# A change to a kernel

A Trainium2 kernel in Tile for eight cores. Each change is traced through the code before it is run; then its result is given, and at the end why.

## The inputs

From the reference program:

~~~python
kernel_name = 'mk_seq_postln_d1_jaxref_r4_67778f'
~~~

The reference program's inputs, by name, type and shape, before any split over the cores:

~~~text
L0_attn_x: bfloat16 [8, 512, 256]
L0_attn_Wqkv: bfloat16 [256, 768]
L0_attn_Wo: bfloat16 [256, 256]
L0_attn_bo: bfloat16 [256]
L0_ffn_ln1_w: bfloat16 [256]
L0_ffn_ln1_b: bfloat16 [256]
L0_ffn_w_qkv: bfloat16 [256, 768]
L0_ffn_w_proj: bfloat16 [256, 256]
L0_ffn_ln2_w: bfloat16 [256]
L0_ffn_ln2_b: bfloat16 [256]
L0_ffn_gate_w: bfloat16 [256, 8]
L0_ffn_gate_b: bfloat16 [8]
L0_ffn_w1: bfloat16 [8, 256, 1024]
L0_ffn_w2: bfloat16 [8, 1024, 256]
~~~

## The kernel

This version passes the check below.

~~~python
import math
import numpy as np
import concourse.bass as bass
from concourse import mybir
from concourse.kernels.custom_comms.mesh import tile_mesh_allgather_device
A = mybir.ActivationFunctionType
ALU = mybir.AluOpType
AX = mybir.AxisListType
BF = mybir.dt.bfloat16
FP = mybir.dt.float16
F32 = mybir.dt.float32
I32 = mybir.dt.int32
U16 = mybir.dt.uint16
T, D, H, HD, E, HID = 512, 256, 16, 16, 8, 1024
NT = T // 128
PAD = 8192
CORES = ("core_a", "core_b", "hbm")
def input_shard_spec():
    return {"L0_attn_x": (CORES, None, None)}
def _tables():
    half = HD // 2
    inv = 1.0 / 10000.0 ** (np.arange(half, dtype=np.float32) / np.float32(half))
    ang = np.arange(T, dtype=np.float32)[None, :] * inv[:, None]
    c, s = np.cos(ang), np.sin(ang)
    ct = np.concatenate([c, c], 0)
    st = np.concatenate([-s, s], 0)
    return np.tile(ct, (8, 1)).astype(np.float32), np.tile(st, (8, 1)).astype(np.float32)
def kernel(tc, ins, outs):
    nc = tc.nc
    ct_np, st_np = _tables()
    p = np.arange(128)
    blk = (p[:, None] // 16 == p[None, :] // 16).astype(np.float32)
    tri = (p[:, None] < p[None, :]).astype(np.float32)
    eye = np.eye(128, dtype=np.float32)
    mask = np.stack([(p // 16) % 2 == 0, (p // 16) % 2 == 1], 1).astype(np.float32)
    cst = np.concatenate([ct_np, st_np], 1)
    rope_d = nc.inline_tensor(cst.astype(mybir.dt.np(BF)), name="rope_d")
    mats_d = nc.inline_tensor(np.concatenate([eye, blk, tri], 1).astype(mybir.dt.np(BF)), name="mats_d")
    eyef_d = nc.inline_tensor(np.concatenate([eye, mask, p[:, None], p[:, None] // 16 == np.arange(8)[None, :], np.tile(2.0 * np.arange(8) * T / 2 + PAD / 2 - 1, (128, 1)), (p[:, None] % 16 == p[None, :] % 16) * 2.0], 1).astype(np.float32), name="eyef_d")
    iot = np.arange(T, dtype=np.float32)
    iota_d = nc.inline_tensor(np.tile(iot, (128, 1)).astype(np.float16), name="iota_d")
    eyeh_d = nc.inline_tensor(eye.astype(np.float16), name="eyeh_d")
    with tc.sbuf_pool(name="w", bufs=1) as wp, tc.sbuf_pool(name="a", bufs=1) as ap, tc.sbuf_pool(name="r", bufs=3) as rp:
        x = wp.tile([128, NT, D], BF, name="x")
        nc.sync.dma_start(out=x[:], in_=ins["L0_attn_x"][0].rearrange("(t p) d -> p t d", p=128))
        mats = wp.tile([128, 3, 128], BF, name="mats")
        nc.scalar.dma_start(out=mats[:], in_=mats_d[:].rearrange("p (a b) -> p a b", a=3))
        identb, blkones, trib = mats[:, 0, :], mats[:, 1, :], mats[:, 2, :]
        wqkv = wp.tile([128, 2, 3 * D], BF, name="wqkv")
        nc.sync.dma_start(out=wqkv[:], in_=ins["L0_attn_Wqkv"][:, :].rearrange("(k p) n -> p k n", p=128))
        rope = wp.tile([128, 2, T], BF, name="rope")
        nc.scalar.dma_start(out=rope[:], in_=rope_d[:].rearrange("p (a b) -> p a b", a=2))
        eyef = wp.tile([128, 147 + 128], F32, name="eyef")
        nc.scalar.dma_start(out=eyef[:], in_=eyef_d[:])
        identf = eyef[:, 0:128]
        eoff = eyef[:, 139:147]
        lmod = eyef[:, 147:275]
        eyeh = wp.tile([128, 128], FP, name="eyeh")
        nc.scalar.dma_start(out=eyeh[:], in_=eyeh_d[:])
        wo = wp.tile([128, 2, D], BF, name="wo")
        nc.sync.dma_start(out=wo[:], in_=ins["L0_attn_Wo"][:, :].rearrange("(k p) n -> p k n", p=128))
        bo = wp.tile([1, D], BF, name="bo")
        nc.sync.dma_start(out=bo[:], in_=ins["L0_attn_bo"][:].rearrange("(o n) -> o n", o=1))
        wqkv2 = wp.tile([128, 2, 3 * D], BF, name="wqkv2")
        nc.sync.dma_start(out=wqkv2[:], in_=ins["L0_ffn_w_qkv"][:, :].rearrange("(k p) n -> p k n", p=128))
        wpj = wp.tile([128, 2, D], BF, name="wpj")
        nc.sync.dma_start(out=wpj[:], in_=ins["L0_ffn_w_proj"][:, :].rearrange("(k p) n -> p k n", p=128))
        lnb = wp.tile([128, 4, 2], BF, name="lnb")
        for i, n in enumerate(("ln1_w", "ln1_b", "ln2_w", "ln2_b")):
            nc.gpsimd.dma_start(out=lnb[:, i, :], in_=ins["L0_ffn_" + n][:].rearrange("(k p) -> p k", p=128), allow_slow_non_contiguous=True) if False else None
        lnrow = wp.tile([8, 128], BF, name="lnrow")
        for i, n in enumerate(("ln1_w", "ln1_b", "ln2_w", "ln2_b")):
            nc.sync.dma_start(out=lnrow[2 * i:2 * i + 2, :], in_=ins["L0_ffn_" + n][:].rearrange("(k p) -> k p", p=128))
        gw = wp.tile([128, 2, E], BF, name="gw")
        nc.sync.dma_start(out=gw[:], in_=ins["L0_ffn_gate_w"][:, :].rearrange("(k p) n -> p k n", p=128))
        gb = wp.tile([1, E], BF, name="gb")
        nc.sync.dma_start(out=gb[:], in_=ins["L0_ffn_gate_b"][:].rearrange("(o n) -> o n", o=1))
        iota = wp.tile([128, T], FP, name="iota")
        nc.sync.dma_start(out=iota[:], in_=iota_d[:])
        w1 = wp.tile([128, E, 2, HID], BF, name="w1")
        w2 = wp.tile([128, E, 8, D], BF, name="w2")
        for e in range(E):
            nc.sync.dma_start(out=w1[:, e], in_=ins["L0_ffn_w1"][e].rearrange("(k p) h -> p k h", p=128))
            nc.sync.dma_start(out=w2[:, e], in_=ins["L0_ffn_w2"][e].rearrange("(k p) h -> p k h", p=128))
        nc.scalar.preload_act_table_set("natural_log_exp_and_others")
        onesr = wp.tile([1, 128], BF, name="onesr")
        nc.vector.memset(onesr[:], 1.0)
        onesb = wp.tile([128, 128], BF, name="onesb")
        nc.vector.memset(onesb[:], 1.0)
        onesh = wp.tile([128, 128], FP, name="onesh")
        nc.vector.memset(onesh[:], 1.0)
        onesf = wp.tile([1, 128], F32, name="onesf")
        nc.vector.memset(onesf[:], 1.0)
        EPS = 1e-5
        eps = wp.tile([128, 3], F32, name="eps")
        nc.vector.memset(eps[:, 0:1], 1e-6)
        nc.vector.memset(eps[:, 1:2], EPS)
        nc.vector.memset(eps[:, 2:3], EPS * EPS)
        vaug1 = wp.tile([128, NT, H, 17], BF, name="vaug1")
        nc.gpsimd.memset(vaug1[:], 1.0)
        vaug2 = wp.tile([128, NT, H, 17], FP, name="vaug2")
        nc.gpsimd.memset(vaug2[:], 1.0)
        wsw = wp.tile([128, 2, 32, 2, 8], BF, name="wsw")
        wv4 = wqkv[:, :, 0:512].rearrange("p k (h c i) -> p k h c i", c=2, i=8)
        for k in range(2):
            nc.vector.tensor_copy(wsw[:, k, :, 0, :], wv4[:, k, :, 1, :])
            nc.vector.tensor_copy(wsw[:, k, :, 1, :], wv4[:, k, :, 0, :])
        wsw2 = wsw[:].rearrange("p k h c i -> p k (h c i)")
        rsum = ap.tile([128, 2, NT, H], F32, name="rsum")
        def attention(psp, pmp, KT, QT, V, O, ai):
            for m in range(2):
                for par in range(2):
                    P = []
                    for kt in range(NT):
                        P.append(atp.tile([128, 4, T], BF, tag="P", name="P", bufs=8))
                        for u in range(2):
                            s = psp.tile([128, 2, T], F32, tag="s", name="s")
                            for j in range(2):
                                g = 2 * u + j
                                r = slice(32 * g, 32 * g + 32)
                                nc.tensor.matmul(s[:, j, :], KT[m][r, kt * 128:(kt + 1) * 128], QT[m][par][r, :], start=True, stop=True)
                            nc.scalar.activation(P[kt][:, 2 * u:2 * u + 2, :], s[:], A.Exp, scale=0.25)
                    av = pmp.tile([128, NT, 4, 17], F32, tag="m", name="av")
                    for t in range(NT):
                        for g in range(4):
                            h = m * 8 + 2 * g + par
                            for kt in range(NT):
                                nc.tensor.matmul(av[:, t, g, :], P[kt][:, g, t * 128:(t + 1) * 128], V[:, kt, h, :], start=(kt == 0), stop=(kt == NT - 1))
                    den = rsum[:, ai].rearrange("p t (m g c) -> p t m g c", m=2, c=2)[:, :, m, :, par]
                    nc.vector.tensor_copy(den, av[:, :, :, 16])
                    rec = rp.tile([128, NT, 4], F32, tag="rec", name="rec")
                    nc.vector.reciprocal(rec[:], den)
                    Ov = O[:].rearrange("p t (m g c i) -> p t m g c i", m=2, c=2, i=16)
                    for t in range(NT):
                        nc.vector.tensor_tensor(Ov[:, t, m, :, par, :], av[:, t, :, 0:16], rec[:, t, :].unsqueeze(2).to_broadcast([128, 4, 16]), ALU.mult)
        def ln_rs(mv, scale, eps_ap, name):
            l = rp.tile([128, 1], F32, tag="lnl", name="lnl")
            nc.scalar.activation(l[:], mv[:, 1:2], A.Ln, bias=eps_ap, scale=scale)
            r = rp.tile([128, 1], F32, tag=name, name=name)
            nc.scalar.activation(r[:], l[:], A.Exp, scale=-0.5)
            return r
        def stats(src):
            st = rp.tile([128, 6], F32, tag="st", name="st")
            nc.vector.bn_stats(st[:], src)
            mv = rp.tile([128, 2], F32, tag="mv", name="mv")
            nc.vector.bn_aggr(mv[:], st[:])
            return mv
        def norm(out, src, mv, r):
            nc.vector.tensor_scalar(out, src, mv[:, 0:1], r[:], ALU.subtract, ALU.mult)
        at_cm = tc.sbuf_pool(name="at", bufs=1)
        atp = at_cm.__enter__()
        x1 = atp.tile([128, NT, D], F32, name="x1")
        x2 = ap.tile([128, NT, D], F32, name="x2")
        x3 = ap.tile([128, NT, D], F32, name="x3")
        z2 = ap.tile([128, NT, D], F32, name="z2")
        z2h = ap.tile([128, NT, D], BF, name="z2h")
        lnc = ap.tile([128, 8], F32, name="lnc")
        hT = atp.tile([128, 2, T], FP, name="hT")
        with tc.psum_pool(name="ps", bufs=3) as psp, tc.psum_pool(name="pm", bufs=2) as pmp:
            def misc(shape, dt=F32):
                return pmp.tile(shape, dt, tag="m", name="m")
            xT = atp.tile([128, 2, T], BF, name="xT")
            for k in range(2):
                m_ = misc([128, NT, 128], BF)
                for t in range(NT):
                    nc.tensor.transpose(m_[:, t, :], x[:, t, k * 128:(k + 1) * 128], identb)
                nc.vector.tensor_copy(xT[:, k, :], m_[:].rearrange("p a b -> p (a b)"))
            m_ = misc([128, 8], BF)
            nc.tensor.transpose(m_[:], lnrow[:], mats[0:8, 0, 0:8])
            nc.vector.tensor_copy(lnc[:], m_[:])
            KT, QT = [], []
            for m in range(2):
                for s_ in range(2):
                    off = (1 - s_) * 256 + m * 128
                    ps = psp.tile([128, 2, T], F32, tag="s", name="s")
                    for k in range(2):
                        nc.tensor.matmul(ps[:, 0, :], wqkv[:, k, off:off + 128], xT[:, k, :], start=(k == 0), stop=(k == 1))
                    for k in range(2):
                        nc.tensor.matmul(ps[:, 1, :], wsw2[:, k, off:off + 128], xT[:, k, :], start=(k == 0), stop=(k == 1))
                    tt = rp.tile([128, 2, T], BF, tag="tt", name="tt")
                    nc.vector.tensor_tensor(tt[:], ps[:], rope[:], ALU.mult)
                    q = rp.tile([128, T], BF, tag="q", name="q")
                    nc.vector.tensor_tensor(q[:], tt[:, 0, :], tt[:, 1, :], ALU.add)
                    sq = rp.tile([128, T], BF, tag="sq", name="sq")
                    nc.vector.tensor_tensor(sq[:], q[:], q[:], ALU.mult)
                    ms = misc([128, T])
                    nc.tensor.matmul(ms[:], blkones, sq[:], start=True, stop=True)
                    l = rp.tile([128, T], F32, tag="l", name="l")
                    nc.scalar.activation(l[:], ms[:], A.Ln, bias=eps[:, 0:1])
                    rr = rp.tile([128, T], BF, tag="rr", name="rr")
                    nc.scalar.activation(rr[:], l[:], A.Exp, scale=-0.5)
                    if s_ == 0:
                        kt_ = atp.tile([128, T], BF, name=f"k1_{m}")
                        nc.vector.tensor_tensor(kt_[:], q[:], rr[:], ALU.mult)
                        KT.append(kt_)
                    else:
                        qq = []
                        for par in range(2):
                            q_ = atp.tile([128, T], BF, name=f"q1_{m}{par}")
                            nc.vector.scalar_tensor_tensor(q_[:], q[:], eyef[:, 128 + par:129 + par], rr[:], ALU.mult, ALU.mult)
                            qq.append(q_)
                        QT.append(qq)
                if m == 0:
                    for t in range(NT):
                        mv_ = misc([128, D])
                        for k in range(2):
                            nc.tensor.matmul(mv_[:], xT[:, k, t * 128:(t + 1) * 128], wqkv[:, k, 512:768], start=(k == 0), stop=(k == 1))
                        nc.vector.tensor_copy(vaug1[:, t, :, 0:16], mv_[:].rearrange("p (h i) -> p h i", h=H))
            O1 = atp.tile([128, NT, D], BF, name="O1")
            attention(psp, pmp, KT, QT, vaug1, O1, 0)
            for t in range(NT):
                mo = misc([128, 2, 128], BF)
                for k in range(2):
                    nc.tensor.transpose(mo[:, k, :], O1[:, t, k * 128:(k + 1) * 128], identb)
                oT = rp.tile([128, 2, 128], BF, tag="oT", name="oT")
                nc.vector.tensor_copy(oT[:], mo[:])
                u = misc([128, D])
                for k in range(2):
                    nc.tensor.matmul(u[:], oT[:, k, :], wo[:, k, :], start=(k == 0), stop=False)
                nc.tensor.matmul(u[:], identb, x[:, t, :], start=False, stop=False)
                nc.tensor.matmul(u[:], onesr[:], bo[:], start=False, stop=True)
                mv = stats(u[:])
                r1 = ln_rs(mv, 1.0, eps[:, 1:2], "r1")
                r2 = ln_rs(mv, 1.0 + EPS, eps[:, 2:3], "r2")
                norm(x1[:, t, :], u[:], mv, r1)
                z = rp.tile([128, D], FP, tag="z", name="z")
                norm(z[:], u[:], mv, r2)
                mz = misc([128, 2, 128], FP)
                for k in range(2):
                    nc.tensor.transpose(mz[:, k, :], z[:, k * 128:(k + 1) * 128], eyeh[:])
                for k in range(2):
                    nc.vector.tensor_scalar(hT[:, k, t * 128:(t + 1) * 128], mz[:, k, :], lnc[:, k:k + 1], lnc[:, 2 + k:3 + k], ALU.mult, ALU.add)
                mv_ = misc([128, D])
                for k in range(2):
                    nc.tensor.matmul(mv_[:], hT[:, k, t * 128:(t + 1) * 128], wqkv2[:, k, 512:768], start=(k == 0), stop=(k == 1))
                nc.vector.tensor_copy(vaug2[:, t, :, 0:16], mv_[:].rearrange("p (h i) -> p h i", h=H))
            KT, QT = [], []
            for m in range(2):
                ps = psp.tile([128, 2, T], F32, tag="s", name="s")
                for s_ in range(2):
                    off = (1 - s_) * 256 + m * 128
                    for k in range(2):
                        nc.tensor.matmul(ps[:, s_, :], wqkv2[:, k, off:off + 128], hT[:, k, :], start=(k == 0), stop=(k == 1))
                kt_ = atp.tile([128, T], FP, name=f"k2_{m}")
                nc.vector.tensor_copy(kt_[:], ps[:, 0, :])
                KT.append(kt_)
                qq = []
                for par in range(2):
                    q_ = atp.tile([128, T], FP, name=f"q2_{m}{par}")
                    nc.vector.tensor_scalar(q_[:], ps[:, 1, :], eyef[:, 128 + par:129 + par], None, ALU.mult)
                    qq.append(q_)
                QT.append(qq)
            O2 = atp.tile([128, NT, D], FP, name="O2")
            attention(psp, pmp, KT, QT, vaug2, O2, 1)
            gwf = ap.tile([128, 2, E], F32, name="gwf")
            nc.vector.tensor_copy(gwf[:], gw[:])
            gbf = ap.tile([1, E], F32, name="gbf")
            nc.vector.tensor_copy(gbf[:], gb[:])
            lg = ap.tile([128, NT, E], F32, name="lg")
            for t in range(NT):
                mo = misc([128, 2, 128], FP)
                for k in range(2):
                    nc.tensor.transpose(mo[:, k, :], O2[:, t, k * 128:(k + 1) * 128], eyeh[:])
                oT = rp.tile([128, 2, 128], FP, tag="oT2", name="oT2")
                nc.vector.tensor_copy(oT[:], mo[:])
                u = misc([128, D])
                for k in range(2):
                    nc.tensor.matmul(u[:], oT[:, k, :], wpj[:, k, :], start=(k == 0), stop=(k == 1))
                nc.vector.tensor_tensor(x2[:, t, :], u[:], x1[:, t, :], ALU.add)
                nc.gpsimd.tensor_tensor(x3[:, t, :], x2[:, t, :], x1[:, t, :], ALU.add)
                mv = stats(x2[:, t, :])
                r1 = ln_rs(mv, 1.0, eps[:, 1:2], "r1")
                norm(z2[:, t, :], x2[:, t, :], mv, r1)
                nc.gpsimd.tensor_copy(z2h[:, t, :], z2[:, t, :])
                mz = misc([128, 2, 128], F32)
                for k in range(2):
                    nc.tensor.transpose(mz[:, k, :], z2[:, t, k * 128:(k + 1) * 128], identf)
                xf = rp.tile([128, 2, 128], F32, tag="xf", name="xf")
                for k in range(2):
                    nc.vector.tensor_scalar(xf[:, k, :], mz[:, k, :], lnc[:, 4 + k:5 + k], lnc[:, 6 + k:7 + k], ALU.mult, ALU.add)
                ml = misc([128, E])
                for k in range(2):
                    nc.tensor.matmul(ml[:], xf[:, k, :], gwf[:, k, :], start=(k == 0), stop=False)
                nc.tensor.matmul(ml[:], onesf[:], gbf[:], start=False, stop=True)
                nc.vector.tensor_copy(lg[:, t, :], ml[:])
            at_cm.__exit__(None, None, None)
            mo_cm = tc.sbuf_pool(name="mo", bufs=1)
            mop = mo_cm.__enter__()
            iotf = mop.tile([128, 32], F32, name="iotf")
            nc.vector.tensor_copy(iotf[:], iota[:, 0:32])
            mx = mop.tile([128, NT], F32, name="mx")
            nc.vector.tensor_reduce(mx[:], lg[:], AX.X, ALU.max)
            oh = mop.tile([128, NT, E], F32, name="oh")
            nc.vector.tensor_tensor(oh[:], lg[:], mx[:].unsqueeze(2).to_broadcast([128, NT, E]), ALU.is_ge)
            rev = mop.tile([128, E], F32, name="rev")
            nc.vector.tensor_scalar(rev[:], iotf[:, 0:E], -1.0, float(E), ALU.mult, ALU.add)
            revb = rev[:].unsqueeze(1).to_broadcast([128, NT, E])
            nc.vector.tensor_tensor(oh[:], oh[:], revb, ALU.mult)
            nc.vector.tensor_reduce(mx[:], oh[:], AX.X, ALU.max)
            ohb = mop.tile([128, NT, E], BF, name="ohb")
            nc.vector.tensor_tensor(ohb[:], revb, mx[:].unsqueeze(2).to_broadcast([128, NT, E]), ALU.is_equal)
            mc = misc([128, NT + 1, E])
            for t in range(NT):
                for t2 in range(t):
                    nc.tensor.matmul(mc[:, t, :], onesb[:], ohb[:, t2, :], start=(t2 == 0), stop=False)
                nc.tensor.matmul(mc[:, t, :], trib, ohb[:, t, :], start=(t == 0), stop=True)
            for t in range(NT):
                nc.tensor.matmul(mc[:, NT, :], onesb[:], ohb[:, t, :], start=(t == 0), stop=(t == NT - 1))
            posE = mop.tile([128, NT, E], F32, name="posE")
            nc.vector.scalar_tensor_tensor(posE[:], mc[:, 0:NT, :], 1.0, ohb[:], ALU.add, ALU.mult)
            cnt = mop.tile([1, E], I32, name="cnt")
            nc.vector.tensor_scalar(cnt[:], mc[0:1, NT, :], 1.0, None, ALU.max)
            sl8 = mop.tile([128, NT, E], F32, name="sl8")
            nc.vector.scalar_tensor_tensor(sl8[:], posE[:], 0.0, eoff.unsqueeze(1).to_broadcast([128, NT, E]), ALU.add, ALU.add)
            nc.vector.tensor_tensor(sl8[:], sl8[:], ohb[:], ALU.mult)
            slot = mop.tile([128, NT], F32, name="slot")
            nc.vector.tensor_reduce(slot[:], sl8[:], AX.X, ALU.add)
            sR = mop.tile([128, NT, 8], F32, name="sR")
            nc.vector.tensor_tensor(sR[:], slot[:].unsqueeze(2).to_broadcast([128, NT, 8]), eyef[:, 131:139].unsqueeze(1).to_broadcast([128, NT, 8]), ALU.mult)
            nc.vector.tensor_scalar(posE[:], posE[:], -1.0, None, ALU.add)
            mi = misc([128, NT * 8])
            nc.tensor.matmul(mi[:], lmod, sR[:].rearrange("p a b -> p (a b)"), start=True, stop=True)
            gi = mop.tile([128, 2, 17], U16, name="gi")
            nc.vector.memset(gi[:], PAD)
            for hf in range(2):
                nc.vector.tensor_copy(gi[:, hf, 0:16], mi[:, hf * 16:(hf + 1) * 16])
        yall = mop.tile([128, PAD + E * T * 2], BF, name="yall")
        nc.gpsimd.memset(yall[:], 0.0)
        ob = mop.tile([128, NT, D], BF, name="ob")
        srP, srA, srV, srI, srO = [], [], [], [], []
        for e in range(E):
            v = nc.tensor.value_load(cnt[0:1, e:e + 1], min_val=1, max_val=T)
            r = nc.tensor.shape_register(e)
            nc.tensor.move_shape([r], [[(1, v)]])
            srP.append(r)
            v = nc.scalar.value_load(cnt[0:1, e:e + 1], min_val=1, max_val=T)
            r = nc.scalar.shape_register(e)
            nc.scalar.move_shape([r], [[(1, v), (T, 2)]])
            srA.append(r)
            v = nc.vector.value_load(cnt[0:1, e:e + 1], min_val=1, max_val=T)
            r3 = [nc.vector.shape_register(8 * i + e) for i in range(3)]
            nc.vector.move_shape(r3, [[(1, v)], [(1, v), (T, 2)], [(2, v), (1, 2)]])
            srV.append(r3[0])
            srI.append(r3[1])
            srO.append(r3[2])
        with tc.psum_pool(name="p2", bufs=1) as pp, tc.sbuf_pool(name="er", bufs=2) as er:
            for e in range(E):
                Pe = er.tile([128, NT, T], BF, tag="Pe", name="Pe")
                for t in range(NT):
                    nc.vector.tensor_scalar(Pe[:, t, :].shape_from_register(srV[e]), iota[:].shape_from_register(srV[e]), posE[:, t, e:e + 1], None, ALU.is_equal)
                xs = er.tile([128, 2, T], BF, tag="xs", name="xs")
                for k in range(2):
                    xp = pp.tile([128, T], F32, tag="xp", name="xp", bufs=2)
                    for t in range(NT):
                        nc.tensor.matmul(xp[:].shape_from_register(srP[e]), z2h[:, t, k * 128:(k + 1) * 128], Pe[:, t, :].shape_from_register(srP[e]), start=(t == 0), stop=(t == NT - 1))
                    nc.vector.tensor_scalar(xs[:, k, :].shape_from_register(srV[e]), xp[:].shape_from_register(srV[e]), lnc[:, 4 + k:5 + k], lnc[:, 6 + k:7 + k], ALU.mult, ALU.add)
                hb = er.tile([128, 8, T], BF, tag="hb", name="hb")
                for mp in range(4):
                    hp = pp.tile([128, 2, T], F32, tag="hp", name="hp", bufs=2)
                    for mi_ in range(2):
                        mt = 2 * mp + mi_
                        for k in range(2):
                            nc.tensor.matmul(hp[:, mi_, :].shape_from_register(srP[e]), w1[:, e, k, mt * 128:(mt + 1) * 128], xs[:, k, :].shape_from_register(srP[e]), start=(k == 0), stop=(k == 1))
                    nc.scalar.activation(hb[:, 2 * mp:2 * mp + 2, :].shape_from_register(srA[e]), hp[:].shape_from_register(srA[e]), A.Gelu_apprx_tanh)
                yp = pp.tile([128, 2, T], F32, tag="yp", name="yp")
                for dt_ in range(2):
                    for kh in range(8):
                        nc.tensor.matmul(yp[:, dt_, :].shape_from_register(srP[e]), w2[:, e, kh, dt_ * 128:(dt_ + 1) * 128], hb[:, kh, :].shape_from_register(srP[e]), start=(kh == 0), stop=(kh == 7))
                yo = yall[:, PAD + e * 2 * T:PAD + (e + 1) * 2 * T].rearrange("p (s d) -> p d s", d=2)
                nc.vector.tensor_copy(yo.shape_from_register(srO[e]), yp[:].shape_from_register(srI[e]))
        with tc.psum_pool(name="p3", bufs=2) as pp:
            for hf in range(2):
                gt = mop.tile([128, 258, 2], BF, name=f"gt{hf}")
                nc.gpsimd.indirect_copy(gt[:], yall[:].rearrange("p (s d) -> p s d", d=2), gi[:, hf, :], True)
                for tt in range(2):
                    t = hf * 2 + tt
                    c = pp.tile([128, 2, 128], BF, tag="c", name="c")
                    for dt_ in range(2):
                        nc.tensor.transpose(c[:, dt_, :], gt[:, tt * 128:(tt + 1) * 128, dt_], identb)
                    u = rp.tile([128, D], F32, tag="uf", name="uf")
                    nc.vector.tensor_tensor(u[:], c[:].rearrange("p a b -> p (a b)"), x3[:, t, :], ALU.add)
                    mv = stats(u[:])
                    r1 = ln_rs(mv, 1.0, eps[:, 1:2], "r1")
                    norm(ob[:, t, :], u[:], mv, r1)
        ev_cm = tc.sbuf_pool(name="ev", bufs=1)
        evp = ev_cm.__enter__()
        every = evp.tile([128, 8, NT * D], BF, name="every")
        tile_mesh_allgather_device(tc, every[:], ob[:].rearrange("p t d -> p (t d)"), "R p f -> S p R f", replica_groups=[list(range(8))])
        for r in range(8):
            nc.sync.dma_start(out=outs[0][r].rearrange("(t p) d -> p t d", p=128), in_=every[:, r, :].rearrange("p (t d) -> p t d", t=NT))
        ev_cm.__exit__(None, None, None)
        mo_cm.__exit__(None, None, None)
~~~

## The check

Each version is built for the chip and then run in the instruction-level simulator with its race detector on. The run must end, and the outputs must be finite and agree with the reference within bounds. A version can fail by a data race, a semaphore race, a deadlock, NaN or inf, wrong values, a read of memory that it has not written, or a refusal by the build. The simulator fills memory that was never written with NaN and refuses most reads of bytes that still belong to an earlier tile. Tile gives a tile its slot at its first write; tiles of one tag take their slots in the order in which the code first writes them, while other ready work may be reordered; a deadlock over slots is found when the kernel is built. The race detector takes semaphore waits and drains, with what follows from them, as order. Queue order serves between TensorE's matmuls and transposes, except in the row-tile case below; on another engine it does not order a compute instruction's write after an earlier compute instruction's read, whatever the distance. It also counts as data races, when nothing orders them, two engines on one PSUM bank and 32-partition quadrant, reads included; two matmuls from different row tiles of one tiling mode into one bank and quadrant; and two Pool instructions in which different Q7 cores both read or both write the same 16 partitions, the cores being counted from each operand's start partition. A wait on an engine's compute instruction covers its earlier compute instructions. Most reads of SBUF or PSUM bytes last written under another tensor's name are refused, padding included.

## Change 1, to the kernel above

~~~diff
--- before.py
+++ after.py
@@ -10,10 +10,8 @@
 FP = mybir.dt.float16
 F32 = mybir.dt.float32
 I32 = mybir.dt.int32
-U16 = mybir.dt.uint16
 T, D, H, HD, E, HID = 512, 256, 16, 16, 8, 1024
 NT = T // 128
-PAD = 8192
 CORES = ("core_a", "core_b", "hbm")
 def input_shard_spec():
     return {"L0_attn_x": (CORES, None, None)}
@@ -36,7 +34,7 @@
     cst = np.concatenate([ct_np, st_np], 1)
     rope_d = nc.inline_tensor(cst.astype(mybir.dt.np(BF)), name="rope_d")
     mats_d = nc.inline_tensor(np.concatenate([eye, blk, tri], 1).astype(mybir.dt.np(BF)), name="mats_d")
-    eyef_d = nc.inline_tensor(np.concatenate([eye, mask, p[:, None], p[:, None] // 16 == np.arange(8)[None, :], np.tile(2.0 * np.arange(8) * T / 2 + PAD / 2 - 1, (128, 1)), (p[:, None] % 16 == p[None, :] % 16) * 2.0], 1).astype(np.float32), name="eyef_d")
+    eyef_d = nc.inline_tensor(np.concatenate([eye, mask, np.zeros((128, 1)), p[:, None] + 128.0 * np.arange(4)[None, :]], 1).astype(np.float32), name="eyef_d")
     iot = np.arange(T, dtype=np.float32)
     iota_d = nc.inline_tensor(np.tile(iot, (128, 1)).astype(np.float16), name="iota_d")
     eyeh_d = nc.inline_tensor(eye.astype(np.float16), name="eyeh_d")
@@ -50,11 +48,9 @@
         nc.sync.dma_start(out=wqkv[:], in_=ins["L0_attn_Wqkv"][:, :].rearrange("(k p) n -> p k n", p=128))
         rope = wp.tile([128, 2, T], BF, name="rope")
         nc.scalar.dma_start(out=rope[:], in_=rope_d[:].rearrange("p (a b) -> p a b", a=2))
-        eyef = wp.tile([128, 147 + 128], F32, name="eyef")
+        eyef = wp.tile([128, 135], F32, name="eyef")
         nc.scalar.dma_start(out=eyef[:], in_=eyef_d[:])
         identf = eyef[:, 0:128]
-        eoff = eyef[:, 139:147]
-        lmod = eyef[:, 147:275]
         eyeh = wp.tile([128, 128], FP, name="eyeh")
         nc.scalar.dma_start(out=eyeh[:], in_=eyeh_d[:])
         wo = wp.tile([128, 2, D], BF, name="wo")
@@ -106,47 +102,45 @@
             nc.vector.tensor_copy(wsw[:, k, :, 0, :], wv4[:, k, :, 1, :])
             nc.vector.tensor_copy(wsw[:, k, :, 1, :], wv4[:, k, :, 0, :])
         wsw2 = wsw[:].rearrange("p k h c i -> p k (h c i)")
+        mhalf = wp.tile([128, 4], F32, name="mhalf")
+        nc.vector.memset(mhalf[:], -0.5)
         rsum = ap.tile([128, 2, NT, H], F32, name="rsum")
-        def attention(psp, pmp, KT, QT, V, O, ai):
-            for m in range(2):
-                for par in range(2):
-                    P = []
+        def scores(KT, QT, m, par, qh, kp):
+            ss = [psp.tile([128, 2, 2, 256], F32, tag="s", name="s") for _ in range(2)]
+            for kk in range(2):
+                for g in range(4):
+                    r = slice(32 * g, 32 * g + 32)
+                    kt = 2 * kp + kk
+                    nc.tensor.matmul(ss[g // 2][:, g % 2, kk, :], KT[m][r, kt * 128:(kt + 1) * 128], QT[m][par][r, qh * 256:(qh + 1) * 256], start=True, stop=True)
+            out = []
+            for u in range(2):
+                P = atp.tile([128, 2, 2, 256], BF, tag="P", name="P", bufs=20)
+                nc.scalar.activation(P[:], ss[u][:], A.Exp, scale=0.25)
+                out.append(P)
+            return out
+        def values(Ps, V, O, ai, m, par, qh):
+            av = pmp.tile([128, 2, 4, 17], F32, tag="av", name="av", bufs=1)
+            for tt in range(2):
+                for g in range(4):
+                    h = m * 8 + 2 * g + par
                     for kt in range(NT):
-                        P.append(atp.tile([128, 4, T], BF, tag="P", name="P", bufs=8))
-                        for u in range(2):
-                            s = psp.tile([128, 2, T], F32, tag="s", name="s")
-                            for j in range(2):
-                                g = 2 * u + j
-                                r = slice(32 * g, 32 * g + 32)
-                                nc.tensor.matmul(s[:, j, :], KT[m][r, kt * 128:(kt + 1) * 128], QT[m][par][r, :], start=True, stop=True)
-                            nc.scalar.activation(P[kt][:, 2 * u:2 * u + 2, :], s[:], A.Exp, scale=0.25)
-                    av = pmp.tile([128, NT, 4, 17], F32, tag="m", name="av")
-                    for t in range(NT):
-                        for g in range(4):
-                            h = m * 8 + 2 * g + par
-                            for kt in range(NT):
-                                nc.tensor.matmul(av[:, t, g, :], P[kt][:, g, t * 128:(t + 1) * 128], V[:, kt, h, :], start=(kt == 0), stop=(kt == NT - 1))
-                    den = rsum[:, ai].rearrange("p t (m g c) -> p t m g c", m=2, c=2)[:, :, m, :, par]
-                    nc.vector.tensor_copy(den, av[:, :, :, 16])
-                    rec = rp.tile([128, NT, 4], F32, tag="rec", name="rec")
-                    nc.vector.reciprocal(rec[:], den)
-                    Ov = O[:].rearrange("p t (m g c i) -> p t m g c i", m=2, c=2, i=16)
-                    for t in range(NT):
-                        nc.vector.tensor_tensor(Ov[:, t, m, :, par, :], av[:, t, :, 0:16], rec[:, t, :].unsqueeze(2).to_broadcast([128, 4, 16]), ALU.mult)
-        def ln_rs(mv, scale, eps_ap, name):
-            l = rp.tile([128, 1], F32, tag="lnl", name="lnl")
-            nc.scalar.activation(l[:], mv[:, 1:2], A.Ln, bias=eps_ap, scale=scale)
-            r = rp.tile([128, 1], F32, tag=name, name=name)
-            nc.scalar.activation(r[:], l[:], A.Exp, scale=-0.5)
-            return r
-        def stats(src):
+                        nc.tensor.matmul(av[:, tt, g, :], Ps[kt // 2][g // 2][:, g % 2, kt % 2, tt * 128:(tt + 1) * 128], V[:, kt, h, :], start=(kt == 0), stop=(kt == NT - 1))
+            den = rsum[:, ai].rearrange("p t (m c g) -> p t m c g", m=2, c=2)[:, 2 * qh:2 * qh + 2, m, par, :]
+            nc.vector.tensor_copy(den, av[:, :, :, 16])
+            rec = rp.tile([128, 2, 4], F32, tag="rec", name="rec")
+            nc.vector.reciprocal(rec[:], den)
+            Ov = O[:].rearrange("p t (m g c i) -> p t m g c i", m=2, c=2, i=16)
+            for tt in range(2):
+                nc.vector.tensor_tensor(Ov[:, 2 * qh + tt, m, :, par, :], av[:, tt, :, 0:16], rec[:, tt, :].unsqueeze(2).to_broadcast([128, 4, 16]), ALU.mult)
+        QUADS = [(m, par) for m in range(2) for par in range(2)]
+        def rsqrt(outp, inp):
+            nc.gpsimd.tensor_tensor(outp, inp, mhalf[:, 0:inp.shape[1]], ALU.pow)
+        def stats(mv, src):
             st = rp.tile([128, 6], F32, tag="st", name="st")
             nc.vector.bn_stats(st[:], src)
-            mv = rp.tile([128, 2], F32, tag="mv", name="mv")
-            nc.vector.bn_aggr(mv[:], st[:])
-            return mv
+            nc.vector.bn_aggr(mv, st[:])
         def norm(out, src, mv, r):
-            nc.vector.tensor_scalar(out, src, mv[:, 0:1], r[:], ALU.subtract, ALU.mult)
+            nc.vector.tensor_scalar(out, src, mv, r, ALU.subtract, ALU.mult)
         at_cm = tc.sbuf_pool(name="at", bufs=1)
         atp = at_cm.__enter__()
         x1 = atp.tile([128, NT, D], F32, name="x1")
@@ -156,9 +150,9 @@
         z2h = ap.tile([128, NT, D], BF, name="z2h")
         lnc = ap.tile([128, 8], F32, name="lnc")
         hT = atp.tile([128, 2, T], FP, name="hT")
-        with tc.psum_pool(name="ps", bufs=3) as psp, tc.psum_pool(name="pm", bufs=2) as pmp:
+        with tc.psum_pool(name="ps", bufs=3) as psp, tc.psum_pool(name="pm", bufs=1) as pmp:
             def misc(shape, dt=F32):
-                return pmp.tile(shape, dt, tag="m", name="m")
+                return pmp.tile(shape, dt, tag="m", name="m", bufs=1)
             xT = atp.tile([128, 2, T], BF, name="xT")
             for k in range(2):
                 m_ = misc([128, NT, 128], BF)
@@ -207,82 +201,119 @@
                             nc.tensor.matmul(mv_[:], xT[:, k, t * 128:(t + 1) * 128], wqkv[:, k, 512:768], start=(k == 0), stop=(k == 1))
                         nc.vector.tensor_copy(vaug1[:, t, :, 0:16], mv_[:].rearrange("p (h i) -> p h i", h=H))
             O1 = atp.tile([128, NT, D], BF, name="O1")
-            attention(psp, pmp, KT, QT, vaug1, O1, 0)
-            for t in range(NT):
-                mo = misc([128, 2, 128], BF)
+            O2 = atp.tile([128, NT, D], FP, name="O2")
+            KT2, QT2 = [], []
+            for m in range(2):
+                KT2.append(atp.tile([128, T], FP, name=f"k2_{m}"))
+                QT2.append([atp.tile([128, T], FP, name=f"q2_{m}{par}") for par in range(2)])
+            gwf = ap.tile([128, 2, E], F32, name="gwf")
+            nc.gpsimd.tensor_copy(gwf[:], gw[:])
+            gbf = ap.tile([1, E], F32, name="gbf")
+            nc.gpsimd.tensor_copy(gbf[:], gb[:])
+            lg = ap.tile([128, NT, E], F32, name="lg")
+            def post1(qh):
+                t0 = 2 * qh
+                mo = misc([128, 2, 2, 128], BF)
+                for tt in range(2):
+                    for k in range(2):
+                        nc.tensor.transpose(mo[:, k, tt, :], O1[:, t0 + tt, k * 128:(k + 1) * 128], identb)
+                oT = rp.tile([128, 2, 2, 128], BF, tag="oT", name="oT")
+                nc.vector.tensor_copy(oT[:], mo[:])
+                u = misc([128, 2, D])
+                for tt in range(2):
+                    nc.tensor.matmul(u[:, tt, :], identb, x[:, t0 + tt, :], start=True, stop=False)
+                    nc.tensor.matmul(u[:, tt, :], onesr[:], bo[:], start=False, stop=False)
+                    for k in range(2):
+                        nc.tensor.matmul(u[:, tt, :], oT[:, k, tt, :], wo[:, k, :], start=False, stop=(k == 1))
+                mv = rp.tile([128, 2, 2], F32, tag="mv", name="mv")
+                for tt in range(2):
+                    stats(mv[:, tt, :], u[:, tt, :])
+                vv = rp.tile([128, 4], F32, tag="vv", name="vv")
+                nc.gpsimd.tensor_scalar(vv[:, 0:2], mv[:, :, 1], 1.0 + EPS, EPS * EPS, ALU.mult, ALU.add)
+                nc.gpsimd.tensor_scalar(vv[:, 2:4], mv[:, :, 1], EPS, None, ALU.add)
+                rs = rp.tile([128, 4], F32, tag="rs", name="rs")
+                rsqrt(rs[:], vv[:])
+                z = rp.tile([128, 2, D], FP, tag="z", name="z")
+                for tt in range(2):
+                    norm(z[:, tt, :], u[:, tt, :], mv[:, tt, 0:1], rs[:, tt:tt + 1])
+                for tt in range(2):
+                    norm(x1[:, t0 + tt, :], u[:, tt, :], mv[:, tt, 0:1], rs[:, 2 + tt:3 + tt])
+                mz = misc([128, 2, 2, 128], FP)
+                for tt in range(2):
+                    for k in range(2):
+                        nc.tensor.transpose(mz[:, k, tt, :], z[:, tt, k * 128:(k + 1) * 128], eyeh[:])
+                c = slice(qh * 256, (qh + 1) * 256)
                 for k in range(2):
-                    nc.tensor.transpose(mo[:, k, :], O1[:, t, k * 128:(k + 1) * 128], identb)
-                oT = rp.tile([128, 2, 128], BF, tag="oT", name="oT")
+                    nc.vector.tensor_scalar(hT[:, k, c], mz[:, k].rearrange("p a b -> p (a b)"), lnc[:, k:k + 1], lnc[:, 2 + k:3 + k], ALU.mult, ALU.add)
+                ps = psp.tile([128, 2, 2, 256], F32, tag="s", name="s")
+                for m in range(2):
+                    for s_ in range(2):
+                        off = (1 - s_) * 256 + m * 128
+                        for k in range(2):
+                            nc.tensor.matmul(ps[:, m, s_, :], wqkv2[:, k, off:off + 128], hT[:, k, c], start=(k == 0), stop=(k == 1))
+                for m in range(2):
+                    nc.vector.tensor_copy(KT2[m][:, c], ps[:, m, 0, :])
+                    for par in range(2):
+                        nc.vector.tensor_scalar(QT2[m][par][:, c], ps[:, m, 1, :], eyef[:, 128 + par:129 + par], None, ALU.mult)
+                mv_ = misc([128, 2, D])
+                for tt in range(2):
+                    t = t0 + tt
+                    for k in range(2):
+                        nc.tensor.matmul(mv_[:, tt, :], hT[:, k, t * 128:(t + 1) * 128], wqkv2[:, k, 512:768], start=(k == 0), stop=(k == 1))
+                for tt in range(2):
+                    nc.vector.tensor_copy(vaug2[:, t0 + tt, :, 0:16], mv_[:, tt, :].rearrange("p (h i) -> p h i", h=H))
+            def post2(qh):
+                t0 = 2 * qh
+                mo = misc([128, 2, 2, 128], FP)
+                for tt in range(2):
+                    for k in range(2):
+                        nc.tensor.transpose(mo[:, k, tt, :], O2[:, t0 + tt, k * 128:(k + 1) * 128], eyeh[:])
+                oT = rp.tile([128, 2, 2, 128], FP, tag="oT2", name="oT2")
                 nc.vector.tensor_copy(oT[:], mo[:])
-                u = misc([128, D])
+                u = misc([128, 2, D])
+                for tt in range(2):
+                    for k in range(2):
+                        nc.tensor.matmul(u[:, tt, :], oT[:, k, tt, :], wpj[:, k, :], start=(k == 0), stop=(k == 1))
+                nc.vector.tensor_tensor(x2[:, t0:t0 + 2, :], u[:], x1[:, t0:t0 + 2, :], ALU.add)
+                nc.gpsimd.tensor_tensor(x3[:, t0:t0 + 2, :], x2[:, t0:t0 + 2, :], x1[:, t0:t0 + 2, :], ALU.add)
+                mv = rp.tile([128, 2, 2], F32, tag="mv", name="mv")
+                for tt in range(2):
+                    stats(mv[:, tt, :], x2[:, t0 + tt, :])
+                vv = rp.tile([128, 4], F32, tag="vv", name="vv")
+                nc.gpsimd.tensor_scalar(vv[:, 0:2], mv[:, :, 1], EPS, None, ALU.add)
+                rs = rp.tile([128, 4], F32, tag="rs", name="rs")
+                rsqrt(rs[:, 0:2], vv[:, 0:2])
+                for tt in range(2):
+                    norm(z2[:, t0 + tt, :], x2[:, t0 + tt, :], mv[:, tt, 0:1], rs[:, tt:tt + 1])
+                nc.gpsimd.tensor_copy(z2h[:, t0:t0 + 2, :], z2[:, t0:t0 + 2, :])
+                xf = rp.tile([128, 2, 2, 128], F32, tag="xf", name="xf", bufs=2)
+                mz = misc([128, 2, 2, 128], F32)
+                for tt in range(2):
+                    for k in range(2):
+                        nc.tensor.transpose(mz[:, k, tt, :], z2[:, t0 + tt, k * 128:(k + 1) * 128], identf)
                 for k in range(2):
-                    nc.tensor.matmul(u[:], oT[:, k, :], wo[:, k, :], start=(k == 0), stop=False)
-                nc.tensor.matmul(u[:], identb, x[:, t, :], start=False, stop=False)
-                nc.tensor.matmul(u[:], onesr[:], bo[:], start=False, stop=True)
-                mv = stats(u[:])
-                r1 = ln_rs(mv, 1.0, eps[:, 1:2], "r1")
-                r2 = ln_rs(mv, 1.0 + EPS, eps[:, 2:3], "r2")
-                norm(x1[:, t, :], u[:], mv, r1)
-                z = rp.tile([128, D], FP, tag="z", name="z")
-                norm(z[:], u[:], mv, r2)
-                mz = misc([128, 2, 128], FP)
-                for k in range(2):
-                    nc.tensor.transpose(mz[:, k, :], z[:, k * 128:(k + 1) * 128], eyeh[:])
-                for k in range(2):
-                    nc.vector.tensor_scalar(hT[:, k, t * 128:(t + 1) * 128], mz[:, k, :], lnc[:, k:k + 1], lnc[:, 2 + k:3 + k], ALU.mult, ALU.add)
-                mv_ = misc([128, D])
-                for k in range(2):
-                    nc.tensor.matmul(mv_[:], hT[:, k, t * 128:(t + 1) * 128], wqkv2[:, k, 512:768], start=(k == 0), stop=(k == 1))
-                nc.vector.tensor_copy(vaug2[:, t, :, 0:16], mv_[:].rearrange("p (h i) -> p h i", h=H))
-            KT, QT = [], []
-            for m in range(2):
-                ps = psp.tile([128, 2, T], F32, tag="s", name="s")
-                for s_ in range(2):
-                    off = (1 - s_) * 256 + m * 128
-                    for k in range(2):
-                        nc.tensor.matmul(ps[:, s_, :], wqkv2[:, k, off:off + 128], hT[:, k, :], start=(k == 0), stop=(k == 1))
-                kt_ = atp.tile([128, T], FP, name=f"k2_{m}")
-                nc.vector.tensor_copy(kt_[:], ps[:, 0, :])
-                KT.append(kt_)
-                qq = []
-                for par in range(2):
-                    q_ = atp.tile([128, T], FP, name=f"q2_{m}{par}")
-                    nc.vector.tensor_scalar(q_[:], ps[:, 1, :], eyef[:, 128 + par:129 + par], None, ALU.mult)
-                    qq.append(q_)
-                QT.append(qq)
-            O2 = atp.tile([128, NT, D], FP, name="O2")
-            attention(psp, pmp, KT, QT, vaug2, O2, 1)
-            gwf = ap.tile([128, 2, E], F32, name="gwf")
-            nc.vector.tensor_copy(gwf[:], gw[:])
-            gbf = ap.tile([1, E], F32, name="gbf")
-            nc.vector.tensor_copy(gbf[:], gb[:])
-            lg = ap.tile([128, NT, E], F32, name="lg")
-            for t in range(NT):
-                mo = misc([128, 2, 128], FP)
-                for k in range(2):
-                    nc.tensor.transpose(mo[:, k, :], O2[:, t, k * 128:(k + 1) * 128], eyeh[:])
-                oT = rp.tile([128, 2, 128], FP, tag="oT2", name="oT2")
-                nc.vector.tensor_copy(oT[:], mo[:])
-                u = misc([128, D])
-                for k in range(2):
-                    nc.tensor.matmul(u[:], oT[:, k, :], wpj[:, k, :], start=(k == 0), stop=(k == 1))
-                nc.vector.tensor_tensor(x2[:, t, :], u[:], x1[:, t, :], ALU.add)
-                nc.gpsimd.tensor_tensor(x3[:, t, :], x2[:, t, :], x1[:, t, :], ALU.add)
-                mv = stats(x2[:, t, :])
-                r1 = ln_rs(mv, 1.0, eps[:, 1:2], "r1")
-                norm(z2[:, t, :], x2[:, t, :], mv, r1)
-                nc.gpsimd.tensor_copy(z2h[:, t, :], z2[:, t, :])
-                mz = misc([128, 2, 128], F32)
-                for k in range(2):
-                    nc.tensor.transpose(mz[:, k, :], z2[:, t, k * 128:(k + 1) * 128], identf)
-                xf = rp.tile([128, 2, 128], F32, tag="xf", name="xf")
-                for k in range(2):
-                    nc.vector.tensor_scalar(xf[:, k, :], mz[:, k, :], lnc[:, 4 + k:5 + k], lnc[:, 6 + k:7 + k], ALU.mult, ALU.add)
-                ml = misc([128, E])
-                for k in range(2):
-                    nc.tensor.matmul(ml[:], xf[:, k, :], gwf[:, k, :], start=(k == 0), stop=False)
-                nc.tensor.matmul(ml[:], onesf[:], gbf[:], start=False, stop=True)
-                nc.vector.tensor_copy(lg[:, t, :], ml[:])
+                    nc.vector.tensor_scalar(xf[:, k], mz[:, k], lnc[:, 4 + k:5 + k], lnc[:, 6 + k:7 + k], ALU.mult, ALU.add)
+                ml = misc([128, 2, E])
+                for tt in range(2):
+                    for k in range(2):
+                        nc.tensor.matmul(ml[:, tt, :], xf[:, k, tt, :], gwf[:, k, :], start=(k == 0), stop=False)
+                    nc.tensor.matmul(ml[:, tt, :], onesf[:], gbf[:], start=False, stop=True)
+                nc.vector.tensor_copy(lg[:, t0:t0 + 2, :], ml[:])
+            for qh in range(2):
+                for m, par in QUADS:
+                    Ps = [scores(KT, QT, m, par, qh, kp) for kp in range(2)]
+                    values(Ps, vaug1, O1, 0, m, par, qh)
+                if qh == 0:
+                    post1(0)
+            P0 = [scores(KT2, QT2, m, par, 0, 0) for m, par in QUADS]
+            post1(1)
+            for i, (m, par) in enumerate(QUADS):
+                values([P0[i], scores(KT2, QT2, m, par, 0, 1)], vaug2, O2, 1, m, par, 0)
+            for i, (m, par) in enumerate(QUADS):
+                values([scores(KT2, QT2, m, par, 1, kp) for kp in range(2)], vaug2, O2, 1, m, par, 1)
+                if i == 0:
+                    post2(0)
+            post2(1)
             at_cm.__exit__(None, None, None)
             mo_cm = tc.sbuf_pool(name="mo", bufs=1)
             mop = mo_cm.__enter__()
@@ -310,24 +341,38 @@
             nc.vector.scalar_tensor_tensor(posE[:], mc[:, 0:NT, :], 1.0, ohb[:], ALU.add, ALU.mult)
             cnt = mop.tile([1, E], I32, name="cnt")
             nc.vector.tensor_scalar(cnt[:], mc[0:1, NT, :], 1.0, None, ALU.max)
+            one8 = mop.tile([128, E], F32, name="one8")
+            nc.vector.memset(one8[:], 1.0)
+            cntf = mop.tile([128, E], F32, name="cntf")
+            nc.vector.tensor_copy(cntf[:], mc[:, NT, :])
+            cum = mop.tile([128, E], F32, name="cum")
+            nc.vector.tensor_tensor_scan(cum[:], one8[:], cntf[:], 0.0, ALU.mult, ALU.add)
+            base = mop.tile([128, E], F32, name="base")
+            nc.vector.tensor_tensor(base[:], cum[:], cntf[:], ALU.subtract)
+            basei = mop.tile([1, E], I32, name="basei")
+            nc.vector.tensor_copy(basei[:], base[0:1, :])
+            bm1 = mop.tile([128, E], F32, name="bm1")
+            nc.vector.tensor_scalar(bm1[:], base[:], -1.0, None, ALU.add)
             sl8 = mop.tile([128, NT, E], F32, name="sl8")
-            nc.vector.scalar_tensor_tensor(sl8[:], posE[:], 0.0, eoff.unsqueeze(1).to_broadcast([128, NT, E]), ALU.add, ALU.add)
+            nc.vector.tensor_tensor(sl8[:], posE[:], bm1[:].unsqueeze(1).to_broadcast([128, NT, E]), ALU.add)
             nc.vector.tensor_tensor(sl8[:], sl8[:], ohb[:], ALU.mult)
             slot = mop.tile([128, NT], F32, name="slot")
             nc.vector.tensor_reduce(slot[:], sl8[:], AX.X, ALU.add)
-            sR = mop.tile([128, NT, 8], F32, name="sR")
-            nc.vector.tensor_tensor(sR[:], slot[:].unsqueeze(2).to_broadcast([128, NT, 8]), eyef[:, 131:139].unsqueeze(1).to_broadcast([128, NT, 8]), ALU.mult)
             nc.vector.tensor_scalar(posE[:], posE[:], -1.0, None, ALU.add)
-            mi = misc([128, NT * 8])
-            nc.tensor.matmul(mi[:], lmod, sR[:].rearrange("p a b -> p (a b)"), start=True, stop=True)
-            gi = mop.tile([128, 2, 17], U16, name="gi")
-            nc.vector.memset(gi[:], PAD)
-            for hf in range(2):
-                nc.vector.tensor_copy(gi[:, hf, 0:16], mi[:, hf * 16:(hf + 1) * 16])
-        yall = mop.tile([128, PAD + E * T * 2], BF, name="yall")
-        nc.gpsimd.memset(yall[:], 0.0)
+            dg = mop.tile([128, NT, 128], FP, name="dg")
+            for t in range(NT):
+                nc.vector.tensor_scalar(dg[:, t, :], eyeh[:], slot[:, t:t + 1], None, ALU.mult)
+            mb = misc([128, T])
+            nc.tensor.matmul(mb[:], onesh[:], dg[:].rearrange("p a b -> p (a b)"), start=True, stop=True)
+            slb = mop.tile([128, T], FP, name="slb")
+            nc.vector.tensor_copy(slb[:], mb[:])
+            PT = mop.tile([128, NT, T], BF, name="PT")
+            for j in range(NT):
+                nc.vector.tensor_scalar(PT[:, j, :], slb[:], eyef[:, 131 + j:132 + j], None, ALU.is_equal)
+        ys = mop.tile([128, 2, 2 * T], BF, name="ys")
+        nc.gpsimd.memset(ys[:], 0.0)
         ob = mop.tile([128, NT, D], BF, name="ob")
-        srP, srA, srV, srI, srO = [], [], [], [], []
+        srP, srA, srV, bases = [], [], [], []
         for e in range(E):
             v = nc.tensor.value_load(cnt[0:1, e:e + 1], min_val=1, max_val=T)
             r = nc.tensor.shape_register(e)
@@ -338,12 +383,13 @@
             nc.scalar.move_shape([r], [[(1, v), (T, 2)]])
             srA.append(r)
             v = nc.vector.value_load(cnt[0:1, e:e + 1], min_val=1, max_val=T)
-            r3 = [nc.vector.shape_register(8 * i + e) for i in range(3)]
-            nc.vector.move_shape(r3, [[(1, v)], [(1, v), (T, 2)], [(2, v), (1, 2)]])
-            srV.append(r3[0])
-            srI.append(r3[1])
-            srO.append(r3[2])
+            r = nc.vector.shape_register(e)
+            nc.vector.move_shape([r], [[(1, v)]])
+            srV.append(r)
+            bases.append(nc.vector.value_load(basei[0:1, e:e + 1], min_val=0, max_val=T))
         with tc.psum_pool(name="p2", bufs=1) as pp, tc.sbuf_pool(name="er", bufs=2) as er:
+            yp = pp.tile([128, 2, T], F32, name="yp")
+            nc.vector.memset(yp[:], 0.0)
             for e in range(E):
                 Pe = er.tile([128, NT, T], BF, tag="Pe", name="Pe")
                 for t in range(NT):
@@ -362,26 +408,34 @@
                         for k in range(2):
                             nc.tensor.matmul(hp[:, mi_, :].shape_from_register(srP[e]), w1[:, e, k, mt * 128:(mt + 1) * 128], xs[:, k, :].shape_from_register(srP[e]), start=(k == 0), stop=(k == 1))
                     nc.scalar.activation(hb[:, 2 * mp:2 * mp + 2, :].shape_from_register(srA[e]), hp[:].shape_from_register(srA[e]), A.Gelu_apprx_tanh)
-                yp = pp.tile([128, 2, T], F32, tag="yp", name="yp")
                 for dt_ in range(2):
                     for kh in range(8):
                         nc.tensor.matmul(yp[:, dt_, :].shape_from_register(srP[e]), w2[:, e, kh, dt_ * 128:(dt_ + 1) * 128], hb[:, kh, :].shape_from_register(srP[e]), start=(kh == 0), stop=(kh == 7))
-                yo = yall[:, PAD + e * 2 * T:PAD + (e + 1) * 2 * T].rearrange("p (s d) -> p d s", d=2)
-                nc.vector.tensor_copy(yo.shape_from_register(srO[e]), yp[:].shape_from_register(srI[e]))
+                nc.vector.tensor_copy(ys[:, :, bass.ds(bases[e], T)], yp[:])
         with tc.psum_pool(name="p3", bufs=2) as pp:
+            yy = mop.tile([128, NT, D], BF, name="yy")
+            for j in range(NT):
+                y = pp.tile([128, 2, 128], BF, tag="c", name="c")
+                for dt_ in range(2):
+                    nc.tensor.transpose(y[:, dt_, :], ys[:, dt_, j * 128:(j + 1) * 128], identb)
+                nc.vector.tensor_copy(yy[:, j, :], y[:].rearrange("p a b -> p (a b)"))
             for hf in range(2):
-                gt = mop.tile([128, 258, 2], BF, name=f"gt{hf}")
-                nc.gpsimd.indirect_copy(gt[:], yall[:].rearrange("p (s d) -> p s d", d=2), gi[:, hf, :], True)
+                c = pp.tile([128, 2, D], F32, tag="cc", name="cc")
                 for tt in range(2):
                     t = hf * 2 + tt
-                    c = pp.tile([128, 2, 128], BF, tag="c", name="c")
-                    for dt_ in range(2):
-                        nc.tensor.transpose(c[:, dt_, :], gt[:, tt * 128:(tt + 1) * 128, dt_], identb)
-                    u = rp.tile([128, D], F32, tag="uf", name="uf")
-                    nc.vector.tensor_tensor(u[:], c[:].rearrange("p a b -> p (a b)"), x3[:, t, :], ALU.add)
-                    mv = stats(u[:])
-                    r1 = ln_rs(mv, 1.0, eps[:, 1:2], "r1")
-                    norm(ob[:, t, :], u[:], mv, r1)
+                    for j in range(NT):
+                        nc.tensor.matmul(c[:, tt, :], PT[:, j, t * 128:(t + 1) * 128], yy[:, j, :], start=(j == 0), stop=(j == NT - 1))
+                u = rp.tile([128, 2, D], F32, tag="uf", name="uf", bufs=2)
+                nc.vector.tensor_tensor(u[:], c[:], x3[:, 2 * hf:2 * hf + 2, :], ALU.add)
+                mv = rp.tile([128, 2, 2], F32, tag="mv", name="mv")
+                for tt in range(2):
+                    stats(mv[:, tt, :], u[:, tt, :])
+                vv = rp.tile([128, 4], F32, tag="vv", name="vv")
+                nc.gpsimd.tensor_scalar(vv[:, 0:2], mv[:, :, 1], EPS, None, ALU.add)
+                rs = rp.tile([128, 4], F32, tag="rs", name="rs")
+                rsqrt(rs[:, 0:2], vv[:, 0:2])
+                for tt in range(2):
+                    norm(ob[:, 2 * hf + tt, :], u[:, tt, :], mv[:, tt, 0:1], rs[:, tt:tt + 1])
         ev_cm = tc.sbuf_pool(name="ev", bufs=1)
         evp = ev_cm.__enter__()
         every = evp.tile([128, 8, NT * D], BF, name="every")
~~~

### Trace

1. Hunks in order.
 - `U16`, `PAD` go; `eyef_d` becomes eye, mask, a zero column, and `p + 128*j` for four j; `eyef` is 135 wide; `eoff` and `lmod` go.
 - `mhalf` is added; `attention` becomes `scores` and `values`; `ln_rs` becomes a Pool `pow`; `stats` and `norm` take APs.
 - Tag "m" drops to one buffer and "av" is new; "P" has 20 buffers of [128,2,2,256].
 - `post1`, `post2` work per half, with the second attention interleaved.
 - Routing gains `cum`, `base`, `basei`, `dg`, `slb`, `PT`; `yall`, `gi`, `gt` and `indirect_copy` go; `ys` and a persistent `yp` arrive.
 - The tail gathers with transposes and a one-hot matmul.

2. Names and columns. `eyef` width is 128 + 2 + 1 + 4 = 135, matching the tile. The mask is at 128:130 and `eyef[:, 131 + j:132 + j]` for j = 0..3 reads 131..134, which hold p + 128j. No printed line after the change uses `PAD`, `lmod`, `ln_rs` or the old `attention`. `onesh` is memset early, before its new reader.

3. PSUM space. "s" is 2·2·256·4 = 4096 B, two banks, times 3 = 6; "av" 544 B is one bank; "m" is one bank, its largest tiles ([128,2,256] F32, [128,2,2,128] F32, [128,512] F32) being 2048 B. The total is 8. p2: `yp` 2, `xp` 2, `hp` 4, total 8. p3: "c" 2 and "cc" 2.

4. SBUF while `at` is open, bytes per partition, small tiles rounded to 32. w: w1 and w2 65536; the rest 23488; total 89024. a: 512 + 12288 + 2048 + 32 + 64 + 32 + 128 = 15104. r: tt 6144, q 3072, sq 3072, l 6144, rr 3072, five small tags 480, oT, oT2 and z 9216, xf 4096, uf 4096, total 39392. at: P 40960; x1 4096; hT, xT, both k1, O1, O2, both k2 at 2048 per line, 12288; q1 and q2 8192; total 65536. The sum is 209056 against about 208 KiB, leaving about 3,800. The later phase loses the 32 KiB `yall`, so it is smaller.

5. Do row tiles meet in one bank? `ss[g // 2][:, g % 2, kk, :]`: index g%2 strides 512 fp32, one bank. g=0 and g=1 take the two banks of ss[0], g=2 and g=3 those of ss[1]. The two kk writes in a bank come from the same g. When a slot returns with another g, the new first write waits for the Exp that read the old tile, and that Exp follows its matmuls. The Trainium skill's warning about different row tiles in one bank is therefore not triggered.

6. Accumulation groups. In `values`, each (tt, g) group runs kt 0..3 to completion before the next start in that bank. In `post1`, `u` opens with `identb ... start=True`, then the bias, then the two `wo` terms, with tt=1 only after tt=0 stops. The PSUM page of the Trainium skill says that a first matmul clears bits, not data, so finished groups survive. `ps[:, m, s_, :]`, `ml` and `cc` also run one group at a time.

7. Half ordering: is anything read before it is written? `post1(0)` writes KT2 and QT2 columns 0:256. P0 uses qh=0, kp=0: K columns 0..255, Q 0..255. After `post1(1)`, kp=1 reads K 256..511. V is read for all kt only after both halves. `post2(0)` runs after every qh=0 `values`, so O2 blocks 0 and 1 are complete.

8. Deadlock on slots? P0 holds 8 of 20 P slots; first-attention tiles release through `values`, which needs only "av". Each later `values` takes at most four tiles, so 12 fits. Tag "m" with one buffer: `mo` ends at `oT`, `u` at the two norms, `mz` at the hT writes, then `mv_`; no tile is written while an older one still awaits something behind it. `mc` is last read by `cntf`, `posE` and `cnt`; `mb` needs `dg`, which needs `slot`, derived from all of these. In "s", two tiles are open in `scores`, and three exist.

9. Norms. `vv[:, 0:2]` is var(1+EPS)+EPS², used by z; `vv[:, 2:4]` is var+EPS, used by x1 through `rs[:, 2 + tt:3 + tt]`. This matches the old r2 and r1. `post2` and the tail write and read only columns 0:2. All Pool operands are in SBUF; `u` in PSUM is touched by VectorE only. The operands are positive, so `pow` with -0.5 is finite. The Trainium skill does not say which engines take `pow`; the printed lines show no conflict. Pool operands all start at partition 0, so cores keep their own partitions. Tile tracks the Pool read of `vv` after the Pool writes.

10. Denominator view: `"p t (m c g)"` gives [128,2,4], the shape of `av[:, :, :, 16]`; the storage order is private. O uses (m g c) with h = 8m+2g+par, consistent with V.

11. Routing. The scan computes 1·state + cntf, an inclusive sum; base = cum − cntf. `sl8` = (pos+1) + base − 1 on the chosen expert, so slots are a permutation of 0..511. fp16 holds them exactly; `mb` sums one nonzero per column. The in-place `posE` decrement follows the `sl8` read and is tracked.

12. Packed output. `bass.ds(bases[e], T)` reaches at most 512+512 = 1024, the width of `ys`. Expert 0 writes 0..511; a middle expert with base 200 writes 200..711, covering the previous expert's tail junk; the last leaves junk only at 512 and beyond. An empty expert computes one token through `cnt` = 1, but the next expert has the same base and overwrites it; an empty last expert lands at 512. The overlapping copies must go in order: both are VectorE writes to one tile, tracked as WAW. Could unwritten `yp` columns be read? `nc.vector.memset(yp[:], 0.0)` covers both banks first, and that output is fp32.

13. Odd bases give 2-byte-aligned bf16 writes. The SBUF page of the Trainium skill permits any element-aligned start, so this is legal.

14. Tail. The transpose of `ys[:, dt_, j*128:...]` gives slot rows and d columns. `PT[:, j, t*128:...]` selects the slot equal to p+128j, and c[token] = that row, finite times one. `c` is read by VectorE after stop. Layout dt·128+d agrees with `x3`.

15. Weighing. No step ends in a failure. Residual risks are the builder's view of Pool `pow`, the eight held base registers, and the margin of about 3.8 KB. The riskiest new access is the dynamic full-width copy into `ys`, closed by the `yp` memset, ascending bases and the 2T width. The forecast is a pass.

Verdict before the run: it passes the check (chance of passing: 83 in 100).

### Result

The version passed the check.

## Why change 1 passed

A near version read memory that it had not written, or went out of bounds:

~~~text
concourse.bass_interp.WorkerFailure: Worker process crashed during simulation: 1 (exit code 1), 2 (exit code 1), 3 (exit code 1), 4 (exit code 1), 5 (exit code 1), 6 (exit code 1), 7 (exit code 1), 8 (exit code 1)
Worker 1 raised RuntimeError: Attempt to read data for psum tensor yp_2100 (id: 122) accessed memory that's potentially conflicting with
- av_1505 (line 122, id: 109)
- m_1645 (line 155, id: 115)
~~~

From that version to this one:

~~~diff
--- before.py
+++ after.py
@@ -389,4 +389,6 @@
             bases.append(nc.vector.value_load(basei[0:1, e:e + 1], min_val=0, max_val=T))
         with tc.psum_pool(name="p2", bufs=1) as pp, tc.sbuf_pool(name="er", bufs=2) as er:
+            yp = pp.tile([128, 2, T], F32, name="yp")
+            nc.vector.memset(yp[:], 0.0)
             for e in range(E):
                 Pe = er.tile([128, NT, T], BF, tag="Pe", name="Pe")
@@ -407,5 +409,4 @@
                             nc.tensor.matmul(hp[:, mi_, :].shape_from_register(srP[e]), w1[:, e, k, mt * 128:(mt + 1) * 128], xs[:, k, :].shape_from_register(srP[e]), start=(k == 0), stop=(k == 1))
                     nc.scalar.activation(hb[:, 2 * mp:2 * mp + 2, :].shape_from_register(srA[e]), hp[:].shape_from_register(srA[e]), A.Gelu_apprx_tanh)
-                yp = pp.tile([128, 2, T], F32, tag="yp", name="yp")
                 for dt_ in range(2):
                     for kh in range(8):
~~~

The most fragile place is the full-width read `nc.vector.tensor_copy(ys[:, :, bass.ds(bases[e], T)], yp[:])`. It reads all 512 columns of both banks. The matmuls, through `.shape_from_register(srP[e])`, write only the expert's count of columns. The deciding rule comes from the check and the message: most reads of bytes last written under another tensor's name are refused, such a copy's included.

The near version allocated `yp` inside the loop with no fill. The message says a read of `yp_2100` touched memory conflicting with `av_1505` and `m_1645`, tiles of the closed attention pools. It does not name the instruction, but in the printed code the full-width copy is the only one that reads `yp` beyond the counted columns. The change moves `yp` before the loop and adds `nc.vector.memset(yp[:], 0.0)`. Every byte then belongs to that one tile, and later experts find zeros or older `yp` results.

The original kernel also allocated `yp` in the loop. There `yp[:].shape_from_register(srI[e])` read only the counted columns.

Surplus columns do no harm to values. Each is overwritten by the next expert at its base, or lands at 512 and beyond, and the tail transposes only columns 0 to 511 of `ys`. By that reading the near version's stale columns would also be discarded on a chip; not run.

The trace in hindsight. The forecast was right. Step 12 decided it, asking whether unwritten `yp` columns could be read and closing that with the memset over both banks.

Step 8 is false in "derived from all of these": `slot` comes from `posE` and, through `bm1`, `cntf`, but not from `cnt`. The `cnt` read of `mc` still waits on nothing behind `mb`.

Step 9 is false in "touched by VectorE only": TensorE matmuls write `u` in PSUM; what matters there is that no Pool instruction touches it. Step 11 is inexact in "one nonzero per column": the column of the token with slot 0 has none, and its sum is still the right 0.

Step 12 is false in "An empty expert computes one token": `cnt` = 1 runs one column, but `posE` is -1 there, so the one column of `Pe` is all zeros and no token is selected.

The SBUF sum of 209056 recounts, leaving about 3,800. Step 9 left Pool `pow` open and step 15 the base registers; the simulator pass settles that both build and run there.

To carry over. When a change replaces a count-limited read of a PSUM tile with a full-width one while the matmuls still write only the counted columns, check that the whole tile is written under its own name before the first read.
